# A change to a kernel

A Trainium2 kernel in raw Bass. Each change is traced through the code before it is run; then its result is given, and at the end why.

## The inputs

The reference program's inputs, by name, type and shape:

~~~text
L0_attn_x: float32 [16, 512, 256]
L0_attn_Wq: float32 [256, 256]
L0_attn_bq: float32 [256]
L0_attn_Wk: float32 [256, 256]
L0_attn_bk: float32 [256]
L0_attn_Wv: float32 [256, 256]
L0_attn_bv: float32 [256]
L0_attn_gamma: float32 [256]
L0_attn_beta: float32 [256]
L0_ffn_router_w: float32 [8, 256]
L0_ffn_experts_bias: float32 [8]
L0_ffn_w1: float32 [8, 256, 512]
L0_ffn_w3: float32 [8, 256, 512]
L0_ffn_w2: float32 [8, 512, 256]
L0_ffn_sw1: float32 [1, 256, 512]
L0_ffn_sw3: float32 [1, 256, 512]
L0_ffn_sw2: float32 [1, 512, 256]
~~~

## The kernel

This version passes the check below. Parts that the changes do not touch are left out, as marked.

~~~python
from contextlib import ExitStack
import concourse.bass as bass
from concourse import mybir
ALU = mybir.AluOpType
ACT = mybir.ActivationFunctionType
AX_X = mybir.AxisListType.X
F32 = mybir.dt.float32
R32 = mybir.dt.float32r
BF16 = mybir.dt.bfloat16
U32 = mybir.dt.uint32
I32 = mybir.dt.int32
P = 128
HIGH_BITS = 0xFFFFF000
MASKED = -float(2**32)
INFINITE = 2.0**127
# ... lines 16 to 22 left out
def await_(engine, sem, count):
    if not isinstance(count, int) or count > 0:
        engine.wait_ge(sem, count)
def chain(engine, sem, per_batch):
    at = [0, 0]
    def begin(batch):
        at[:] = [batch, 0]
    def mark(ins):
        at[1] += 1
        ins.then_inc(sem, 1)
    def link(ins):
        mark(ins)
        engine.wait_ge(sem, at[0] * per_batch + at[1])
    def end():
        assert at[1] == per_batch, tuple(at)
    return begin, mark, link, end
def attention_phase(nc, t, part_dram, xn_dram, expert_rows, plan):
    B, S, C = t["x"].shape
    H = 16
    D = C // H
    NT = S // P
    NC = C // P
# ... lines 45 to 59 left out
    with ExitStack() as ctx:
        def sb(name, shape, dt=F32):
            return ctx.enter_context(nc.sbuf_tensor(name, shape, dt))
# ... lines 63 to 70 left out
        zeros = sb("zeros", [P, NT, C])
        bv_b = sb("bv_b", [P, C])
        rbias_b = sb("rbias_b", [P, E])
        one = sb("one", [1, 1])
        bcol = sb("bcol", [P, 2 * NC])
        wqk = [sb(f"wqk_{s}", [P, NC, 2 * NC, P], R32) for s in "hl"]
        wv = [sb(f"wv_{s}", [P, NC, C + E], R32) for s in "hl"]
        x_sb, xn = sb("x_sb", [P, NT, C]), sb("xn", [P, NT, C])
        ln_a, ln_q, ln_t = sb("ln_a", [P, NT, C]), sb("ln_q", [P, NT, C]), sb("ln_t", [P, NT, C])
        lanes = sb("lanes", [P, NT, 16])
        brow, browp = ln_q[0:1, 0:2].rearrange("p t c -> p (t c)"), ln_q[0:1, 2:4].rearrange("p t c -> p (t c)")
# ... lines 82 to 87 stand in the diff
        xhl = sb("xhl", [P, 2, NC, S], R32)
        qf, r1 = sb("qf", [P, 2 * NC, S]), sb("r1", [P, 2 * NC, S])
        parts = sb("parts", [P, 3, 2 * NC, S], BF16)
        tri = r1[:, 0, 0:P]
        vtmp = sb("vtmp", [P, NT, C])
        q_aug = [sb(f"q_aug{i}", [P, H, S], BF16) for i in range(2)]
        k_aug = [sb(f"k_aug{i}", [P, H, S], BF16) for i in range(2)]
        v_aug = [sb(f"v_aug{i}", [P, NT, H, 32]) for i in range(2)]
        mx = sb("mx", [P, NT, H])
        nm = sb("nm", [P, 2, NT, 2, HH], BF16)
        negT = sb("negT", [2 * HH, 2, S], BF16)
# ... lines 99 to 104 left out
        pick, scan = sb("pick", [P, 2, GT, E]), sb("scan", [P, GT, E])
        both, bothb = sb("both", [P, GT, E]), sb("bothb", [P, GT + 1, E], BF16)
        first_of = sb("first_of", [P, 2, GT])
        countdown, carry, carry_i = sb("countdown", [P, E]), sb("carry", [P, E]), sb("carry_i", [P, E], I32)
        region, small, small_i = sb("region", [P, E]), sb("small", [P, 3, E]), sb("small_i", [P, E], I32)
        trib, ones = sb("trib", [P, P], BF16), sb("ones", [P, P], BF16)
        chunk_at_i, chunk_at = sb("chunk_at_i", [P, CHUNKS], I32), sb("chunk_at", [P, CHUNKS])
        after = sb("after", [P, CHUNKS, E - 1])
        chunk_f = sb("chunk_f", [P, 2, CHUNKS])
        s_ps = [ps(f"s_ps{i}", [P, S]) for i in range(2)]
        st_ps = [ps(f"st_ps{i}", [P, S]) for i in range(2)]
# ... lines 116 to 130 stand in the diff
            [sem(f"{n}{i}") for i in range(2)] for n in (
                "qk_written", "aug_loaded", "nm_ready", "neg_ps", "neg_out", "neg_stored", "neg_loaded", "row_in",
                "scattered"))
        AUG_DMAS = 2 * NPAIR + 2
        s_units = []
        for half_ in range(2):
            for q in reversed(range(NT)):
                keys = P * (q + 1)
                heads = S // keys
                s_units += [(q, h, heads, keys) for h in range(HH * half_, HH * (half_ + 1), heads)]
        st_units = []
        for g in range(GROUPS):
            for j in range(NT):
                heads = S // (S - P * j)
                st_units += [(g, j, h, heads) for h in range(0, GH, heads)]
        NU = len(s_units)
        NU2 = NU // 2
        assert len(st_units) == NU and NU % 4 == 0
        first_unit = {(g, j): min(u for u, v in enumerate(st_units) if v[:2] == (g, j))
                      for g in range(GROUPS) for j in range(NT)}
        last_unit = {(g, j): max(u for u, v in enumerate(st_units) if v[:2] == (g, j))
                     for g in range(GROUPS) for j in range(NT)}
        NPV = GROUPS * NT
        AT_NEG = (26, 2)
# ... lines 155 to 176 stand in the diff
        AT_RANK_LAST = 10
        AT_SLOT_LAST = (12, 13)
        AT_TABLE = (15, 17, 19)
        def group_at(i):
            return (i - 2) // GB if i >= 2 and (i - 2) % GB == 0 and i < B else None
        def scattered_in(i):
            if i == B - 1:
                return list(range(B - GB, B))
            return [i - 3] if 3 <= i < B - 1 else []
        def unit_view(bank, heads, width):
            return bank[:, 0:heads * width].rearrange("p (h k) -> p h k", h=heads)
# ... lines 188 to 194 left out
        def _(sp):
            end_reg = ctx.enter_context(sp.register("end"))
            wst = qf[:].rearrange("p a (c n) -> p a c n", c=NC)
            sp.dma_start(wst[:, 0], t["wq"].rearrange("(c p) n -> p c n", p=P)).then_inc(w_in, 16)
            sp.dma_start(wst[:, 1], t["wk"].rearrange("(c p) n -> p c n", p=P)).then_inc(w_in, 16)
            sp.dma_start(wst[:, 2], t["wv"].rearrange("(c p) n -> p c n", p=P)).then_inc(w_in, 16)
            def load_x(b):
                sp.dma_start(x_sb[:], t["x"][b].rearrange("(t p) c -> p t c", p=P)).then_inc(x_in, 16)
            load_x(0)
            for dst, src in ((bv_b, t["bv"]), (rbias_b, t["rb"])):
                sp.dma_start(dst[:], src.rearrange("(a n) -> a n", a=1).to_broadcast([P, src.shape[0]])
                             ).then_inc(rows_in, 16)
            sp.dma_start(rw_sb[:], t["rw"]).then_inc(rows_in, 16)
# ... lines 208 to 214 stand in the diff
                await_(sp, xn_stored, 16 * (b + 1))
                sp.dma_start(xrow[:, b % 2], xn_dram[b].rearrange("(t p) c -> p t c", p=P)).then_inc(row_in[b % 2], 16)
            def fill_ends():
                await_(sp, table_ready, 1)
                for k in range(2):
                    await_(sp, scattered[k], 16 * 2 * NT * (B // 2))
                for e in range(E):
                    sp.reg_load(end_reg, carry_i[0:1, e:e + 1])
                    end = sp.snap(end_reg)
                    sp.dma_start(expert_rows[bass.ds(end, S), :].rearrange("(t p) c -> p t c", p=P), zeros[:]
                                 ).then_inc(filled, 16)
# ... lines 226 to 233 left out
            def store_masks(b):
                await_(sp, mk_out, b + 1)
# ... lines 236 to 254 left out
            def body(i, par, tail, attend, maxima, project, norm):
                if maxima:
                    await_(sp, st_scored, NU * i)
# ... lines 258 to 261 left out
                if project:
                    store_norm(i + 2)
                if norm and (not isinstance(i, int) or i + 4 < B):
                    await_(sp, a_ready, i + 4)
                    load_x(i + 4)
                if project:
# ... lines 268 to 270 left out
                if tail:
                    await_(sp, o_normed, GROUPS * i)
                    sp.dma_start(part_dram[i - 1].rearrange("(t p) c -> p t c", p=P), y[:]).then_inc(y_stored, 16)
                if project:
                    if attend:
                        await_(sp, st_scored, NU * i + NU2)
# ... lines 277 to 288 left out
            await_(sp, xn_stored, 16 * B)
            await_(sp, y_stored, 16 * B)
        @block.gpsimd
        def _(pool):
# ... lines 293 to 298 left out
            gp.affine_select(out=identf[:], in_=identf[:], compare_op=ALU.is_equal, fill=0.0, base=0,
                             pattern=[[-1, P]], channel_multiplier=1).then_inc(consts, 1)
            gp.affine_select(out=cmaskf[:, 0], in_=cmaskf[:, 0], compare_op=ALU.is_ge, fill=MASKED, base=0,
                             pattern=[[-1, P]], channel_multiplier=1).then_inc(consts, 1)
            gp.affine_select(out=cmaskf[:, 1], in_=cmaskf[:, 1], compare_op=ALU.is_ge, fill=MASKED, base=0,
# ... lines 304 to 321 left out
            def second(b, k):
                u = TILE_ORDER[k]
                await_(pool, qf_ready, 2 * NC * b + k + 1)
                gp.tensor_tensor(r1[:, u], qf[:, u], parts[:, 0, u], ALU.subtract).then_inc(r1_done, 1)
            def third(b, k):
                u = TILE_ORDER[k]
                await_(pool, b1_done, 2 * NC * b + k + 1)
                gp.tensor_tensor(parts[:, 2, u], r1[:, u], parts[:, 1, u], ALU.subtract).then_inc(b2_done, 1)
            quot_begin, _, quot, quot_end = chain(pool, chain_quot, 5)
            def quotient(b):
                quot_begin(b)
                wide = [P, NT, C]
                high_root, low_root, minus_reciprocal = (
                    sm[:, k].rearrange("p (t o) -> p t o", o=1).to_broadcast(wide) for k in (DH, DL, NRD))
                product = r1[:, 0:2].rearrange("p a (t c) -> p (a t) c", c=C)
                await_(pool, q_ready, b + 1)
                await_(pool, b1_done, 2 * NC * b)
                quot(gp.tensor_tensor(ln_t[:], ln_q[:], high_root, ALU.mult))
                quot(gp.tensor_tensor(ln_t[:], ln_t[:], ln_a[:], ALU.subtract))
                quot(gp.tensor_tensor(product, ln_q[:], low_root, ALU.mult))
                quot(gp.tensor_tensor(ln_t[:], ln_t[:], product, ALU.add))
                quot(gp.tensor_tensor(product, ln_t[:], minus_reciprocal, ALU.mult))
                quot_end()
                await_(pool, xn_stored, 16 * b)
                await_(pool, xt_ps, NC * b)
                gp.tensor_tensor(xn[:], ln_q[:], product, ALU.add).then_inc(normed, 1)
            await_(pool, rows_in, 16 * 5)
            def body(i, par, tail, attend, maxima, project, norm):
                for b in scattered_in(i):
                    scatter(b)
                if project:
# ... lines 353 to 355 left out
                if project:
                    third(i + 2, 1)
                if norm:
                    await_(pool, v1_ready, i + 4)
                    gp.tensor_tensor(sm[:, 2], sm[:, 1], half[:], ALU.pow).then_inc(s1_ready, 1)
                if project:
                    second(i + 2, 2)
                if project:
# ... lines 364 to 370 left out
        def _(act):
            fn = nc.scalar.activation
            def exps(b, u):
                g, j, h, heads = st_units[u]
                w = S - P * j
                await_(act, st_scored, NU * b + u + 1)
                if u == first_unit[g, j]:
                    await_(act, pv_done, NPV * b + NT * g + j - 1)
                fn(pT[:, j % 2, h:h + heads, 0:w], unit_view(st_ps[u % 2], heads, w), ACT.Exp).then_inc(exp_done, 1)
            def copy_out(b, g):
                await_(act, pv_done, NPV * b + NT * (g + 1))
                await_(act, o_ps, GROUPS * b + g - 1)
                fn(oTs[:, g % 2], oT[g % 2][:], ACT.Copy).then_inc(ot_copied, 1)
# ... lines 384 to 387 left out
            def x_high(b, c):
                await_(act, xt_ps, NC * b + c + 1)
                fn(xhl[:, 0, c], misc[1 - c][:], ACT.Copy).then_inc(xh_done, 1)
            def tile_out(b, k):
                u = TILE_ORDER[k]
                await_(act, qk_ps, 2 * NC * b + k + 1)
# ... lines 394 to 398 left out
                fn(qf[:, u], misc[K_BANK[k]][:], ACT.Relu, bias=bcol[:, u:u + 1], scale=scale).then_inc(qf_ready, 1)
            await_(act, bcol_ok, 1)
            def body(i, par, tail, attend, maxima, project, norm):
                for s in range(NU):
# ... lines 403 to 408 left out
                    if s == AT_RELU and maxima:
                        await_(act, v_out, NT * (i + 2))
                        await_(act, pv_done, NPV * i)
                        fn(v_aug[1 - par][:, :, :, 0:D], vtmp[:].rearrange("p t (h d) -> p t h d", h=H),
                           ACT.Relu).then_inc(vaug_done, 1)
                    if s in AT_X and project:
                        x_high(i + 2, AT_X.index(s))
                    if s in AT_K and project:
# ... lines 417 to 419 left out
                    if s == AT_MASK and project:
                        await_(act, mk_ps, i + 3)
                        await_(act, mk_stored, 16 * (i + 2))
                        fn(mkT[:], misc[1][0:2 * NT, 0:P // 2].bitcast(BF16), ACT.Copy).then_inc(mk_out, 1)
# ... lines 424 to 427 left out
                    if s == AT_SQUARE and norm:
                        await_(act, a_ready, i + 4)
                        fn(ln_t[:], ln_a[:], ACT.Square).then_inc(sq_done, 1)
# ... lines 431 to 434 left out
        def _(dve):
            vec = nc.vector
            _, setup_mark, setup, _ = chain(dve, setup_sem, 0)
# ... lines 438 to 455 left out
            for a in range(2):
                for c in range(NC):
                    src = wst[:, a, c].rearrange("p (t h d) -> p t d h", t=NC, h=HT)
                    hi, lo = (w[:, c, NC * a:NC * (a + 1)].rearrange("p t (d h) -> p t d h", h=HT) for w in wqk)
                    for tt in range(NC):
                        setup(vec.tensor_copy(hi[:, tt], src[:, tt]))
                        setup_mark(vec.tensor_tensor(lo[:, tt], src[:, tt], hi[:, tt].bitcast(F32), ALU.subtract))
            setup(vec.tensor_copy(wv[0][:, :, 0:C], wst[:, 2]))
            setup(vec.tensor_tensor(wv[1][:, :, 0:C], wst[:, 2], wv[0][:, :, 0:C].bitcast(F32), ALU.subtract))
            await_(dve, rows_in, 16 * 5)
            for a in range(2):
                vec.tensor_copy(browp[:, C * a:C * (a + 1)].rearrange("o (t d h) -> o t d h", t=NC, h=HT),
                                brow[:, C * a:C * (a + 1)].rearrange("o (t h d) -> o t d h", t=NC, h=HT)
                                ).then_inc(w_cut, 1)
            await_(dve, rw_ps, 1)
            rwp = misc[0][:, 0:NC * E].rearrange("p (c e) -> p c e", c=NC)
            setup(vec.tensor_copy(wv[0][:, :, C:C + E], rwp))
            vec.tensor_tensor(wv[1][:, :, C:C + E], rwp, wv[0][:, :, C:C + E].bitcast(F32), ALU.subtract
                              ).then_inc(rw_cut, 1)
# ... lines 475 to 481 stand in the diff
                t1 = tree1[:].rearrange("p t (a b) -> p t a b", b=4)
                do(vec.tensor_tensor(t1[:, :, 0], v[:, :, 0], v[:, :, 1], ALU.add))
                do(vec.tensor_tensor(t1[:, :, 1], v[:, :, 2], v[:, :, 3], ALU.add))
                fold4(t1[:, :, 0], t1[:, :, 1], final, do)
            def fold4(a, b, final, do):
                do(vec.tensor_tensor(tree2[:], a, b, ALU.add))
                t2 = tree2[:].rearrange("p t (a b) -> p t a b", b=2)
                do(vec.tensor_tensor(tree3[:], t2[:, :, :, 0], t2[:, :, :, 1], ALU.add))
                do(vec.tensor_tensor(final, tree3[:, :, 0], tree3[:, :, 1], ALU.add))
            def ln_mean(b):
                ln_begin(b)
                await_(dve, x_in, 16 * (b + 1))
                ln(vec.tensor_reduce(lanes[:], x_sb[:].rearrange("p t (k l) -> p t l k", l=16), AX_X, ALU.add))
            def ln_mean_fold(b):
# ... lines 496 to 501 stand in the diff
            def ln_var(b):
                await_(dve, sq_done, b + 1)
                ln(vec.tensor_reduce(lanes[:, :, 0:8], ln_t[:].rearrange("p t (w k) -> p t w k", k=C // 8), AX_X,
                                     ALU.add))
            def ln_var_fold(b):
                fold4(lanes[:, :, 0:4], lanes[:, :, 4:8], sm[:, SUM], ln)
                vec.tensor_scalar(sm[:, V1], sm[:, SUM], 1.0 / C, LN1_EPS, ALU.mult, ALU.add).then_inc(v1_ready, 1)
            s = [sm[:, k] for k in range(20)]
            def ln_root(b):
                await_(dve, s1_ready, b + 1)
                ln(vec.reciprocal(s[R0], s[S0]))
                ln(vec.tensor_tensor(s[Q1], s[V1], s[R0], ALU.mult))
                ln(vec.tensor_tensor(s[T1], s[Q1], s[S0], ALU.add))
                ln(vec.tensor_scalar(s[D1], s[T1], 0.5, None, ALU.mult))
                ln_mark(vec.reciprocal(s[R1], s[D1]))
                ln(vec.tensor_scalar(s[SH].bitcast(U32), s[D1].bitcast(U32), HIGH_BITS, None, ALU.bitwise_and))
            def ln_root_end(b):
                ln(vec.tensor_tensor(s[SL], s[D1], s[SH], ALU.subtract))
                ln(vec.tensor_tensor(s[REM], s[SH], s[SH], ALU.mult))
                ln(vec.tensor_tensor(s[T2], s[V1], s[REM], ALU.subtract))
                ln(vec.tensor_tensor(s[REM], s[SH], s[SL], ALU.mult))
                ln(vec.scalar_tensor_tensor(s[T3], s[REM], -2.0, s[T2], ALU.mult, ALU.add))
                ln(vec.tensor_tensor(s[T2], s[SL], s[SL], ALU.mult))
                ln(vec.tensor_tensor(s[REM], s[T3], s[T2], ALU.subtract))
                ln(vec.tensor_tensor(s[T3], s[REM], s[R1], ALU.mult))
                ln(vec.scalar_tensor_tensor(s[ROOT], s[T3], 0.5, s[D1], ALU.mult, ALU.add))
                ln_mark(vec.reciprocal(s[RD], s[ROOT]))
                ln(vec.tensor_scalar(s[DH].bitcast(U32), s[ROOT].bitcast(U32), HIGH_BITS, None, ALU.bitwise_and))
                ln_mark(vec.tensor_tensor(s[DL], s[ROOT], s[DH], ALU.subtract))
                ln(vec.tensor_scalar(s[NRD], s[RD], -1.0, None, ALU.mult))
            def ln_quotient(b):
                for i in range(NT):
                    last = vec.tensor_scalar(ln_q[:, i], ln_a[:, i], sm[:, RD, i:i + 1], None, ALU.mult)
                ln(last)
# ... lines 536 to 551 stand in the diff
                                  ).then_inc(xl_done, 1)
            def second_part(b, k):
                await_(dve, r1_done, 2 * NC * b + k + 1)
                u = TILE_ORDER[k]
                vec.tensor_copy(parts[:, 1, u], r1[:, u]).then_inc(b1_done, 1)
            def values_out(b, q):
                await_(dve, v_ps, NT * b + q + 1)
                if q == 0:
                    await_(dve, vaug_done, b)
                bank = misc[V_BANK[q]]
                vec.tensor_tensor(vtmp[:, q], bank[:, 0:C], bv_b[:], ALU.add)
                vec.tensor_tensor(logits[:, b, q], bank[:, C:C + E], rbias_b[:], ALU.add).then_inc(v_out, 1)
            def row_maximum(b, u):
                q, h, heads, keys = s_units[u]
                await_(dve, s_scored, NU * b + u + 1)
                vec.tensor_reduce(mx[:, q, h:h + heads], unit_view(s_ps[u % 2], heads, keys), AX_X, ALU.max
                                  ).then_inc(s_max, 2)
            def minus_maxima(b, tt):
# ... lines 570 to 572 left out
                neg(vec.tensor_scalar(nm[:, tt, :, 0], m, -1.0, None, ALU.mult))
                vec.scalar_tensor_tensor(nm[:, tt, :, 1], m, -1.0, nm[:, tt, :, 0], ALU.mult, ALU.subtract
                                         ).then_inc(nm_ready[tt], 1)
            def normalise(b, g):
                await_(dve, o_ps, GROUPS * b + g + 1)
                await_(dve, o_normed, GROUPS * b + g)
                om = misc[O_BANK[g]][:].rearrange("p (t h e) -> p t h e", t=NT, h=GH)
                vec.tensor_tensor(rsum[:], om[:, :, :, D], mq[:, b].rearrange("p (t o) -> p t o", o=1).to_broadcast(
                    [P, NT, GH]), ALU.add).then_inc(chain_norm, 1)
                await_(dve, chain_norm, 2 * (GROUPS * b + g) + 1)
                vec.reciprocal(rsum[:], rsum[:]).then_inc(chain_norm, 1)
                await_(dve, chain_norm, 2 * (GROUPS * b + g) + 2)
                yg = y[:, :, GH * D * g:GH * D * (g + 1)].rearrange("p t (h d) -> p t h d", h=GH)
                vec.tensor_tensor(yg, om[:, :, :, 0:D], rsum[:].rearrange("p t (h o) -> p t h o", o=1).to_broadcast(
                    [P, NT, GH, D]), ALU.mult).then_inc(o_normed, 1)
            route_begin, _, route, route_end = chain(dve, chain_route, 16)
# ... lines 589 to 597 left out
            def best_value(g, a):
# ... lines 599 to 602 left out
                route(vec.tensor_reduce(best, group_scores(g, a), AX_X, ALU.max))
                route(vec.tensor_tensor(scan[:], group_scores(g, a), each(best), ALU.is_equal))
            def best_expert(g, a):
                route(vec.tensor_tensor(scan[:], scan[:], across(countdown[:]), ALU.mult))
                route(vec.tensor_reduce(first_of[:, a], scan[:], AX_X, ALU.max))
            def first_pick(g):
                route(vec.tensor_tensor(pick[:, 0], across(countdown[:]), each(first_of[:, 0]), ALU.is_equal))
                route(vec.scalar_tensor_tensor(both[:], pick[:, 0], LOWEST, group_scores(g, 0), ALU.mult, ALU.add))
            def second_pick(g):
                route(vec.tensor_tensor(pick[:, 1], across(countdown[:]), each(first_of[:, 1]), ALU.is_equal))
                vec.tensor_tensor(bothb[:, 0:GT], pick[:, 0], pick[:, 1], ALU.add).then_inc(both_ready, 1)
            def group_ranks(g):
                await_(dve, ranks_ready, g + 1)
                counts = misc[0][:, 0:(GT + 1) * E].rearrange("p (t e) -> p t e", e=E)
                route(vec.tensor_tensor(both[:], counts[:, 0:GT], across(carry[:]), ALU.add))
                vec.tensor_tensor(carry[:], counts[:, GT], carry[:], ALU.add).then_inc(ranks_read, 1)
                await_(dve, ranks_read, g + 1)
            def group_slots(g):
                for a in range(2):
                    route(vec.tensor_tensor(scan[:], pick[:, a], both[:], ALU.mult))
                    route(vec.tensor_reduce(plan["slot_f"][:, a, GT * g:GT * (g + 1)], scan[:], AX_X, ALU.add))
# ... lines 624 to 643 left out
            _, table_mark, table, _ = chain(dve, chain_table, 0)
            sizes, gaps = small[:, 2], plan["gaps"][:]
            def table_sizes():
                table_mark(vec.tensor_copy(carry_i[:], carry[:]))
                table(vec.tensor_scalar(small[:, 0], carry[:], float(S - 1), None, ALU.add))
# ... lines 649 to 652 left out
                table(vec.tensor_tensor(sizes, small[:, 0], region[:], ALU.subtract))
                table_mark(vec.tensor_scalar(gaps, sizes, -1.0, float(STRIDE), ALU.mult, ALU.add))
                table(vec.tensor_copy(small[:, 0], sizes))
            def table_ends():
                cur, reach = 0, 1
                while reach < E:
                    table_mark(vec.tensor_copy(small[:, 1 - cur, 0:reach], small[:, cur, 0:reach]))
                    table(vec.tensor_tensor(small[:, 1 - cur, reach:], small[:, cur, reach:],
                                            small[:, cur, 0:E - reach], ALU.add))
                    cur, reach = 1 - cur, 2 * reach
                assert cur == 1
            def table_chunks():
# ... lines 665 to 669 left out
                table(vec.tensor_reduce(chunk_f[:, 0], after[:], AX_X, ALU.add))
                table(vec.tensor_tensor(after[:], after[:], skips, ALU.mult))
                table(vec.tensor_reduce(chunk_f[:, 1], after[:], AX_X, ALU.add))
                table(vec.tensor_tensor(chunk_f[:, 1], chunk_f[:, 1], chunk_at[:], ALU.add))
# ... lines 674 to 676 left out
            def body(i, par, tail, attend, maxima, project, norm):
                for s in range(NU):
# ... lines 679 to 685 left out
                    if project:
# ... lines 687 to 694 left out
                    if group_at(i) is not None:
                        if project:
                            route_group(group_at(i), s, AT_BEST, AT_SLOT)
# ... lines 698 to 700 left out
                        if s == AT_TABLE[0]:
                            table_sizes()
                        if s == AT_TABLE[1]:
                            table_ends()
                        if s == AT_TABLE[2]:
                            table_chunks()
                    if attend:
                        if s == AT_NORMALISE[0]:
                            await_(dve, y_stored, 16 * i)
                            normalise(i, 0)
                        if s == AT_NORMALISE[1]:
# ... lines 712 to 722 stand in the diff
                            ln_var(i + 3)
                        if s == AT_NORM[4]:
                            ln_var_fold(i + 3)
                        if s == AT_NORM[5]:
                            ln_root(i + 3)
                        if s == AT_NORM[6]:
                            ln_root_end(i + 3)
                        if s == AT_NORM[7]:
# ... lines 731 to 741 stand in the diff
        @block.tensor
        def _(pe):
            mm, tp = nc.tensor.matmul, nc.tensor.transpose
            await_(pe, consts_dve, 1)
            await_(pe, rows_in, 16 * 5)
            for c in range(NC):
                last = tp(misc[0][:, E * c:E * (c + 1)], rw_sb[:, P * c:P * (c + 1)], identf[0:E, 0:E])
            last.then_inc(rw_ps, 1)
            await_(pe, w_cut, 2)
            for u in range(2 * NC):
                last = mm(misc[1][:, u:u + 1], browp[0:1, P * u:P * (u + 1)], one[:], start=True, stop=True)
# ... lines 753 to 759 left out
            def transposes(b, c):
                for i in range(NT):
                    last = tp(misc[1 - c][:, P * i:P * (i + 1)], xn[:, i, P * c:P * (c + 1)], identf[:])
                last.then_inc(xt_ps, 1)
            def project_tile(b, k):
                u = TILE_ORDER[k]
                for c in range(NC):
                    last = three(misc[K_BANK[k]][:], [w[:, c, u] for w in wqk], [xhl[:, a, c] for a in range(2)],
                                 c == 0, c == NC - 1)
                last.then_inc(qk_ps, 1)
            def values(b, q):
                for c in range(NC):
                    last = three(misc[V_BANK[q]][:, 0:C + E], [xhl[:, a, c, P * q:P * (q + 1)] for a in range(2)],
# ... lines 773 to 778 stand in the diff
                if u % NU2 == 0:
                    await_(pe, aug_loaded[u // NU2], 16 * AUG_DMAS * (b + 1))
                await_(pe, s_max, 2 * NU * b + 2 * (u - 1))
                q, h0, heads, keys = s_units[u]
                v = unit_view(s_ps[u % 2], heads, keys)
                for n in range(heads):
                    mm(v[:, n], q_aug[par][0:ROWS_S, h0 + n, P * q:P * (q + 1)], k_aug[par][0:ROWS_S, h0 + n, 0:keys],
                       start=True, stop=False)
                    last = mm(v[:, n, keys - P:keys], identb[:], cmask[:, 0], start=False, stop=True)
                last.then_inc(s_scored, 1)
# ... lines 789 to 794 left out
            def column_scores(b, par, u):
                if u % NU2 == 0:
                    await_(pe, neg_loaded[u // NU2], 16 * (b + 1))
                await_(pe, exp_done, NU * b + u - 1)
# ... lines 799 to 805 left out
                last.then_inc(st_scored, 1)
            def weigh(b, par, g, j):
                if (g, j) == (0, 0):
                    await_(pe, vaug_done, b + 1)
                await_(pe, exp_done, NU * b + last_unit[g, j] + 1)
                if j == 0:
                    await_(pe, ot_copied, GROUPS * b + g - 1)
# ... lines 813 to 816 left out
                last.then_inc(pv_done, 1)
            def output_rows(b, g):
                await_(pe, ot_copied, GROUPS * b + g + 1)
                for i in range(NT):
                    last = tp(misc[O_BANK[g]][:, P * i:P * (i + 1)], oTs[:, g % 2, P * i:P * (i + 1)], identf[:])
                last.then_inc(o_ps, 1)
# ... lines 823 to 831 left out
            def body(i, par, tail, attend, maxima, project, norm):
                for s in range(NU):
                    b = i + 2
                    if s == AT_NEG[1] and attend:
                        if tail:
                            await_(pe, o_normed, GROUPS * i - 1)
                        else:
                            await_(pe, v_out, NT * (i + 2) - 1)
                        maxima_rows(i, 1)
                    if s == AT_ROWS[3] and tail:
                        await_(pe, v_out, NT * (min(i + 2, B) if isinstance(i, int) else i + 2))
                        await_(pe, o_normed, GROUPS * i - 2)
                        if group_at(i - 1) is not None:
                            await_(pe, ranks_read, group_at(i - 1) + 1)
# ... lines 846 to 852 stand in the diff
                        if s == AT_X[1]:
                            await_(pe, o_normed, GROUPS * i)
                            transposes(b, 1)
                        if s == AT_K[0]:
                            await_(pe, xl_done, NC * (b + 1))
                            project_tile(b, 0)
# ... lines 859 to 871 stand in the diff
                            await_(pe, qf_ready, 2 * NC * b + 3)
                        await_(pe, o_normed, GROUPS * i)
                        if group_at(i) is not None and not project:
                            await_(pe, ranks_read, group_at(i) + 1)
# ... lines 876 to 882 stand in the diff
                        if s == AT_V[0]:
                            await_(pe, qf_ready, 2 * NC * b + 3)
                            await_(pe, o_normed, GROUPS * i + 1)
# ... lines 886 to 891 stand in the diff
                        if project:
                            await_(pe, v_out, NT * b + 1)
                        await_(pe, o_normed, GROUPS * i + 1)
                        output_rows(i, 1)
                    if project:
                        if s == AT_V[2]:
                            await_(pe, v_out, NT * b + 2)
                            values(b, 2)
                        if s == AT_V[3]:
                            await_(pe, v_out, NT * b + 1)
                            await_(pe, o_normed, GROUPS * i + 2)
                            values(b, 3)
                    if s == AT_ROWS[2] and attend:
                        if project:
# ... lines 906 to 910 left out
                    if group_at(i) is not None and project and s == AT_RANK:
                        await_(pe, v_out, NT * (b + 1))
                        await_(pe, o_normed, GROUPS * i + 2)
                        ranks(group_at(i))
                    if group_at(i) is not None and not project and s == AT_RANK_LAST:
                        await_(pe, o_normed, GROUPS * i)
# ... lines 917 to 928 left out
def ffn_phase(nc, t, part_dram, xn_dram, expert_rows, plan, out):
    B, S, C = t["x"].shape
    E, _, HID = t["w1"].shape
    NT, NC, NH = S // P, C // P, HID // P
# ... lines 933 to 939 left out
    with ExitStack() as ctx:
        def sb(name, shape, dt=F32):
            return ctx.enter_context(nc.sbuf_tensor(name, shape, dt))
# ... lines 943 to 972 left out
        (w_high, w_low, xr_in, xt_ps, xh_done, xl_done, gu_ready, silu_done, h_done, hh_done, hl_done, y_ready, y_out,
         y_stored, stored, gate_chain, exp_ready, consts, final_chain, final_done, params_in, norm_in, res_in,
         sum_ready, res_ready, row_sums, mean_ready, centred, vs_done, out_chain, y_scaled, norm_read,
         norm_stored, placed) = [sem(n) for n in (
             "w_high w_low xr_in xt_ps xh_done xl_done gu_ready silu_done h_done hh_done hl_done y_ready y_out "
             "y_stored stored gate_chain exp_ready consts final_chain final_done params_in norm_in res_in "
# ... lines 979 to 1004 left out
        def _(sp):
# ... lines 1006 to 1024 left out
            def load_x(n, src):
                if not known(n) or n:
                    sp.wait_ge(xt_ps, NC * n)
# ... lines 1028 to 1044 left out
            def store_result(r):
                sp.wait_ge(y_out, r + 1)
                sp.dma_start(expert_results[bass.ds(r * S, S), :].rearrange("(t p) c -> p t c", p=P), yo[:]
                             ).then_inc(y_stored, 16)
# ... lines 1049 to 1091 left out
        def _(pool):
# ... lines 1093 to 1097 left out
            gp.affine_select(out=ident[:], in_=ident[:], compare_op=ALU.is_equal, fill=0.0, base=0,
                             pattern=[[-1, P]], channel_multiplier=1).then_inc(consts, 1)
            def cut_low(k, par, pieces=range(PIECES)):
                for q in pieces:
                    high, low, raw = piece(q, par)
                    pool.wait_ge(w_high, k * PIECES + (q + 1))
                    gp.tensor_tensor(low, raw, high.bitcast(F32), ALU.subtract).then_inc(w_low, 1)
# ... lines 1105 to 1113 left out
            def norm_sum(pair):
                pool.wait_ge(norm_in, 32 * pair)
                gp.tensor_tensor(out_sum, out_sum, out_y, ALU.add).then_inc(sum_ready, 1)
            def norm_beta(pair):
                pool.wait_ge(res_in, 16 * pair)
                gp.tensor_tensor(out_res, out_res, beta_b[:].rearrange("p (o c) -> p o c", o=1).to_broadcast(
                    [P, NT, C]), ALU.add).then_inc(res_ready, 1)
            def norm_root(pair):
                pool.wait_ge(vs_done, pair)
                gp.tensor_tensor(outs[2], vs[:], fixed[:, 0], ALU.mult).then_inc(out_chain, 1)
                pool.wait_ge(out_chain, 8 * pair - 7)
                gp.tensor_tensor(outs[3], outs[2], fixed[:, 1], ALU.add).then_inc(out_chain, 1)
# ... lines 1126 to 1128 left out
                gp.tensor_tensor(outs[5], outs[4], outs[4], ALU.mult).then_inc(out_chain, 1)
                pool.wait_ge(out_chain, 8 * pair - 4)
                gp.tensor_tensor(outs[6], outs[5], outs[3], ALU.mult).then_inc(out_chain, 1)
                pool.wait_ge(out_chain, 8 * pair - 3)
                gp.tensor_tensor(outs[5], outs[6], fixed[:, 3], ALU.mult).then_inc(out_chain, 1)
                pool.wait_ge(out_chain, 8 * pair - 2)
                gp.tensor_tensor(outs[6], outs[5], fixed[:, 4], ALU.add).then_inc(out_chain, 1)
                pool.wait_ge(out_chain, 8 * pair - 1)
                gp.tensor_tensor(outs[8], outs[6], outs[4], ALU.mult).then_inc(out_chain, 1)
            def norm_end(pair):
# ... lines 1139 to 1141 left out
                gp.tensor_tensor(out_whole, out_y, out_res, ALU.add).then_inc(norm_read, 1)
# ... lines 1143 to 1156 left out
            pool.wait_ge(y_stored, 16 * CHUNKS)
# ... lines 1158 to 1160 left out
        def _(act):
# ... lines 1162 to 1173 left out
            def x_high(n, par):
                for c in range(NC):
                    act.wait_ge(xt_ps, NC * n + c + 1)
                    fn(xc[par][:, 0, c], xt[:, c], ACT.Copy).then_inc(xh_done, 1)
# ... lines 1178 to 1210 left out
            def copy_result(r):
                act.wait_ge(y_ready, r + 1)
                if not known(r) or r:
                    act.wait_ge(y_stored, 16 * r)
# ... lines 1215 to 1228 left out
        def _(dve):
            vec = nc.vector
            _, _, link, _ = chain(dve, gate_chain, 0)
            def tile(n, par, m):
# ... lines 1233 to 1235 left out
                vec.tensor_tensor(hf[:, m % 2], sil[:, m % 2], gu[m % 2][:, 1], ALU.mult).then_inc(h_done, 1)
                dve.wait_ge(hh_done, NH * n + m + 1)
                vec.tensor_tensor(hid[par][1][:, m], hf[:, m % 2], hid[par][0][:, m].bitcast(F32), ALU.subtract
                                  ).then_inc(hl_done, 1)
            def x_low(n, par):
                for c in range(NC):
                    dve.wait_ge(xh_done, NC * n + c + 1)
                    vec.tensor_tensor(xc[par][:, 1, c], xt[:, c], xc[par][:, 0, c].bitcast(F32), ALU.subtract
                                      ).then_inc(xl_done, 1)
            def add_shared(c):
# ... lines 1246 to 1248 left out
                vec.tensor_tensor(at, yp[:], at, ALU.add).then_inc(y_out, 1)
            def norm_centre(pair):
                dve.wait_ge(sum_ready, pair)
                vec.tensor_reduce(outs[0], out_sum, AX_X, ALU.add).then_inc(row_sums, 1)
                dve.wait_ge(mean_ready, pair)
                for i in range(NT):
                    last = vec.scalar_tensor_tensor(out_y[:, i], out_sum[:, i], sm2[:, 1, i:i + 1], gamma_b[:],
                                                    ALU.add, ALU.mult)
# ... lines 1257 to 1264 left out
            def complete(c, k):
# ... lines 1266 to 1270 left out
                for i in range(NT):
                    at = acc[:, c % ACC, i]
                    last = vec.scalar_tensor_tensor(at, got[:, c % GOT, k, i],
                                                    gate[:, 3 + k, NT * c + i:NT * c + i + 1], at,
                                                    ALU.mult, ALU.add)
# ... lines 1276 to 1289 left out
            link(vec.tensor_tensor(gate[:, 0], plan["best"][:, 1], plan["best"][:, 0], ALU.subtract))
            dve.wait_ge(exp_ready, 1)
            link(vec.tensor_scalar(gate[:, 2], gate[:, 1], 1.0, None, ALU.add))
            link(vec.reciprocal(gate[:, 3], gate[:, 2]))
            link(vec.tensor_tensor(gate[:, 4], gate[:, 1], gate[:, 3], ALU.mult))
            x_low(0, 0)
            at = plan["slot_f"][:]
            for e in range(1, E):
                link(vec.tensor_scalar(passed[:], plan["slot_f"][:], float(region_rows(B * S, S) * e),
                                       plan["gaps"][:, e - 1:e], ALU.is_ge, ALU.mult))
                link(vec.tensor_tensor(place_f[:], at, passed[:], ALU.subtract))
# ... lines 1301 to 1309 left out
        def _(pe):
            mm, tp = nc.tensor.matmul, nc.tensor.transpose
            PRODUCTS = ((0, 0), (0, 1), (1, 0))
            def transposes(n):
                pe.wait_ge(xr_in, 16 * (n + 1))
                if not known(n) or n:
                    pe.wait_ge(xl_done, NC * n)
                for c in range(NC):
                    for i in range(NT):
                        last = tp(xt[:, c, P * i:P * (i + 1)], xr[:, i, P * c:P * (c + 1)], ident[:])
                    last.then_inc(xt_ps, 1)
# ... lines 1321 to 1343 left out
            def routed_step(r, par, begins, ends):
                pe.wait_ge(w_low, PIECES * r + 4)
                pe.wait_ge(xl_done, NC * (r + 1))
# ... lines 1347 to 1353 left out
            def shared_step(n, par, c):
                wpar = CHUNKS % 2
                pe.wait_ge(w_low, PIECES * (CHUNKS + 1))
                pe.wait_ge(xl_done, NC * (n + 1))
# ... lines 1358 to 1368 left out
def program(nc, t, out):
    B, S, C = t["x"].shape
    E, NT = t["rw"].shape[0], S // P
# ... lines 1372 to 1403 left out
~~~

## The check

Each version is built for the chip and then run in the instruction-level simulator with its race detector on. The run must end, and the outputs must be finite and agree with the reference within bounds. A version can fail by a data race, a semaphore race, a deadlock, NaN or inf, wrong values, a read of memory that it has not written, or a refusal by the build. The simulator fills memory that was never written with NaN and refuses most reads of bytes that still belong to an earlier tile.

## Change 1, to the kernel above

~~~diff
--- before.py
+++ after.py
@@ -82,6 +82,8 @@
         rw_sb = ln_t[0:E, 0]
         tree1, tree2, tree3 = sb("tree1", [P, NT, 8]), sb("tree2", [P, NT, 4]), sb("tree3", [P, NT, 2])
         sm = sb("sm", [P, 20, NT])
+        mlanes, msum = sb("mlanes", [P, NT, 16]), sb("msum", [P, NT])
+        mtree1, mtree2, mtree3 = sb("mtree1", [P, NT, 8]), sb("mtree2", [P, NT, 4]), sb("mtree3", [P, NT, 2])
         msk, mq = sb("msk", [P, NT]), sb("mq", [P, B, NT])
         mk = sb("mk", [P, 2, NT], BF16)
         mkT = sb("mkT", [2 * NT, P], BF16)
@@ -116,15 +118,15 @@
         misc = [ps(f"misc{i}", [P, 512]) for i in range(2)]
         oT = [ps(f"oT{i}", [P, 512]) for i in range(2)]
         (w_in, rows_in, consts, consts_dve, w_cut, rw_ps, rw_cut, setup_sem, bcol_ps, bcol_ok, pads, x_in,
-         a_ready, sq_done, v1_ready, s1_ready, xn_ready, xt_ps, xh_done, xl_done, xn_stored, cleared,
+         a_ready, sq_done, v1_ready, s1_ready, mk_ready, xt_ps, xh_done, xl_done, xn_stored, cleared,
          qk_ps, qf_ready, r1_done, b1_done, b2_done, v_ps, v_out, vaug_done, mk_ps, mk_out,
          mk_stored, s_scored, s_max, st_scored, exp_done, pv_done, ot_copied, o_ps, o_normed,
-         y_stored, chain_ln, chain_neg, chain_norm, chain_quot, q_ready, normed,
+         y_stored, chain_ln, chain_neg, chain_norm, chain_quot, chain_mask, q_ready, normed,
          both_ready, ranks_ready, ranks_read, routes_ready, table_ready, chain_route, chain_table, filled) = [sem(n) for n in (
              "w_in rows_in consts consts_dve w_cut rw_ps rw_cut setup_sem bcol_ps bcol_ok pads x_in a_ready "
-             "sq_done v1_ready s1_ready xn_ready xt_ps xh_done xl_done xn_stored cleared qk_ps "
+             "sq_done v1_ready s1_ready mk_ready xt_ps xh_done xl_done xn_stored cleared qk_ps "
              "qf_ready r1_done b1_done b2_done v_ps v_out vaug_done mk_ps mk_out mk_stored s_scored s_max "
-             "st_scored exp_done pv_done ot_copied o_ps o_normed y_stored chain_ln chain_neg chain_norm chain_quot "
+             "st_scored exp_done pv_done ot_copied o_ps o_normed y_stored chain_ln chain_neg chain_norm chain_quot chain_mask "
              "q_ready normed both_ready ranks_ready ranks_read routes_ready table_ready chain_route chain_table "
              "filled").split()]
         qk_written, aug_loaded, nm_ready, neg_ps, neg_out, neg_stored, neg_loaded, row_in, scattered = (
@@ -155,22 +157,23 @@
         AT_ROWS = (22, 29, 37, 4)
         AT_X = (5, 7)
         AT_K = (10, 11, 15, 17)
-        AT_MASK = 13
+        AT_MASK = 20
         AT_V = (26, 27, 31, 32)
         AT_COPY = (14, 24, 34, 0)
         AT_NEG_OUT = (24, 1)
         AT_RELU = 4
-        AT_SQUARE = 9
+        AT_SQUARE = 8
         AT_NORMALISE = (23, 29, 40, 5)
         AT_X_LOW = (5, 8)
         AT_SECOND = (11, 13, 17, 23)
         AT_V_OUT = (26, 28, 31, 33)
-        AT_NORM = (1, 2, 3, 14, 15, 18, 20, 24, 26, 41, 42)
+        AT_NORM = (35, 37, 2, 11, 12, 18, 20, 25, 27)
+        AT_MASKS = (13, 14, 16)
         K_BANK, V_BANK, O_BANK = (1, 0, 0, 1), (0, 1, 1, 0), (0, 0, 1, 0)
         S0, V1, R0, Q1, T1, D1, R1, SH, SL, REM, T2, T3, ROOT, RD, NRD, DH, DL, SUM, MEAN = (
             2, 1, 0, 3, 4, 5, 6, 7, 8, 9, 10, 11, 12, 13, 14, 15, 16, 17, 18)
         TILE_ORDER = [t_ + NC * w for t_ in range(NC) for w in range(2)]
-        AT_BEST = (4, 6, 9, 10, 12, 16)
+        AT_BEST = (0, 1, 3, 30, 31, 33)
         AT_RANK = 36
         AT_SLOT = (38, 39)
         AT_BEST_LAST = (2, 3, 4, 5, 6, 7)
@@ -208,7 +211,7 @@
             sp.dma_start(brow[:, 0:C], t["bq"].rearrange("(a n) -> a n", a=1)).then_inc(rows_in, 16)
             sp.dma_start(brow[:, C:2 * C], t["bk"].rearrange("(a n) -> a n", a=1)).then_inc(rows_in, 16)
             def store_norm(b):
-                await_(sp, xn_ready, b + 1)
+                await_(sp, normed, b + 1)
                 sp.dma_start(xn_dram[b].rearrange("(t p) c -> p t c", p=P), xn[:]).then_inc(xn_stored, 16)
             def fetch(b):
                 await_(sp, scattered[b % 2], 16 * 2 * NT * (b // 2))
@@ -475,7 +478,7 @@
             await_(dve, bcol_ps, 1)
             vec.tensor_scalar(bcol[:, 0:NC], misc[1][:, 0:NC], float(D) ** -0.5, None, ALU.mult)
             vec.tensor_copy(bcol[:, NC:2 * NC], misc[1][:, NC:2 * NC]).then_inc(bcol_ok, 1)
-            ln_begin, ln_mark, ln, ln_end = chain(dve, chain_ln, 40)
+            ln_begin, ln_mark, ln, ln_end = chain(dve, chain_ln, 31)
             neg_begin, _, neg, neg_end = chain(dve, chain_neg, 2)
             def fold(src16, final, do):
                 v = src16.rearrange("p t (a b) -> p t a b", b=4)
@@ -496,6 +499,7 @@
                 fold(lanes[:], sm[:, SUM], ln)
             def ln_centre(b):
                 ln(vec.tensor_scalar(sm[:, MEAN], sm[:, SUM], 1.0 / C, None, ALU.mult))
+                await_(dve, normed, b)
                 for i in range(NT):
                     last = vec.tensor_scalar(ln_a[:, i], x_sb[:, i], sm[:, MEAN, i:i + 1], None, ALU.subtract)
                 last.then_inc(a_ready, 1)
@@ -536,16 +540,24 @@
             def ln_quotient_bits(b):
                 vec.tensor_scalar(ln_q[:].bitcast(U32), ln_q[:].bitcast(U32), HIGH_BITS, None, ALU.bitwise_and
                                   ).then_inc(q_ready, 1)
+            mask_begin, mask_mark, mask, mask_end = chain(dve, chain_mask, 9)
             def ln_masks(b):
+                mask_begin(b)
                 await_(dve, normed, b + 1)
-                ln(vec.tensor_reduce(lanes[:], xn[:].rearrange("p t (k l) -> p t l k", l=16), AX_X, ALU.add))
+                mask(vec.tensor_reduce(mlanes[:], xn[:].rearrange("p t (k l) -> p t l k", l=16), AX_X, ALU.add))
+            def ln_masks_fold(b):
+                v, t1, t2 = (x[:].rearrange("p t (a b) -> p t a b", b=w) for x, w in ((mlanes, 4), (mtree1, 4), (mtree2, 2)))
+                mask(vec.tensor_tensor(t1[:, :, 0], v[:, :, 0], v[:, :, 1], ALU.add))
+                mask(vec.tensor_tensor(t1[:, :, 1], v[:, :, 2], v[:, :, 3], ALU.add))
+                mask(vec.tensor_tensor(mtree2[:], t1[:, :, 0], t1[:, :, 1], ALU.add))
+                mask(vec.tensor_tensor(mtree3[:], t2[:, :, :, 0], t2[:, :, :, 1], ALU.add))
+                mask(vec.tensor_tensor(msum[:], mtree3[:, :, 0], mtree3[:, :, 1], ALU.add))
             def ln_masks_end(b):
-                fold(lanes[:], sm[:, SUM], ln)
-                ln(vec.tensor_scalar(msk[:], sm[:, SUM], 0.0, None, ALU.not_equal))
+                mask(vec.tensor_scalar(msk[:], msum[:], 0.0, None, ALU.not_equal))
                 await_(dve, mk_ps, b)
-                ln_mark(vec.tensor_scalar(mq[:, b], msk[:], 0.0, INFINITE, ALU.is_equal, ALU.mult))
-                ln_mark(vec.tensor_scalar(mk[:, 0], msk[:], 1.0, None, ALU.mult))
-                vec.tensor_scalar(mk[:, 1], msk[:], 1.0, -MASKED, ALU.subtract, ALU.mult).then_inc(xn_ready, 1)
+                mask_mark(vec.tensor_scalar(mq[:, b], msk[:], 0.0, INFINITE, ALU.is_equal, ALU.mult))
+                mask_mark(vec.tensor_scalar(mk[:, 0], msk[:], 1.0, None, ALU.mult))
+                vec.tensor_scalar(mk[:, 1], msk[:], 1.0, -MASKED, ALU.subtract, ALU.mult).then_inc(mk_ready, 1)
             def x_low(b, c):
                 await_(dve, xh_done, NC * b + c + 1)
                 vec.tensor_tensor(xhl[:, 1, c], misc[1 - c][:], xhl[:, 0, c].bitcast(F32), ALU.subtract
@@ -712,11 +724,10 @@
                             normalise(i, 1)
                         if s == AT_NORMALISE[2]:
                             normalise(i, 2)
+                    if i == -3 and s == 0:
+                        ln_mean(0)
+                        ln_mean_fold(0)
                     if norm:
-                        if s == AT_NORM[0]:
-                            ln_mean(i + 3)
-                        if s == AT_NORM[1]:
-                            ln_mean_fold(i + 3)
                         if s == AT_NORM[2]:
                             ln_centre(i + 3)
                         if s == AT_NORM[3]:
@@ -731,11 +742,20 @@
                             ln_quotient(i + 3)
                         if s == AT_NORM[8]:
                             ln_quotient_bits(i + 3)
-                        if s == AT_NORM[9]:
-                            ln_masks(i + 3)
-                        if s == AT_NORM[10]:
-                            ln_masks_end(i + 3)
                             ln_end()
+                    if 0 <= i + 4 < B:
+                        if s == AT_NORM[0]:
+                            ln_mean(i + 4)
+                        if s == AT_NORM[1]:
+                            ln_mean_fold(i + 4)
+                    if project:
+                        if s == AT_MASKS[0]:
+                            ln_masks(i + 2)
+                        if s == AT_MASKS[1]:
+                            ln_masks_fold(i + 2)
+                        if s == AT_MASKS[2]:
+                            ln_masks_end(i + 2)
+                            mask_end()
                 if maxima:
                     neg_end()
             iterations(dve, body)
@@ -773,6 +793,7 @@
                                  [w[:, c] for w in wv], c == 0, c == NC - 1)
                 last.then_inc(v_ps, 1)
             def mask_rows(b):
+                await_(pe, mk_ready, b + 1)
                 tp(misc[1][0:2 * NT, 0:P // 2].bitcast(BF16), mk[:].rearrange("p a t -> p (a t)"), identb[:]
                    ).then_inc(mk_ps, 1)
             def row_scores(b, par, u):
@@ -846,7 +867,7 @@
                         output_rows(i - 1, 3)
                     if project:
                         if s == AT_X[0]:
-                            await_(pe, xn_ready, b + 1)
+                            await_(pe, normed, b + 1)
                             await_(pe, neg_out[1], i + 1)
                             await_(pe, v_out, NT * b)
                             transposes(b, 0)
@@ -859,13 +880,13 @@
                         if s == AT_K[1]:
                             project_tile(b, 1)
                         if s == AT_MASK:
-                            await_(pe, qf_ready, 2 * NC * b + 1)
+                            await_(pe, qf_ready, 2 * NC * b + 4)
                             mask_rows(b)
                         if s == AT_K[2]:
                             await_(pe, qf_ready, 2 * NC * b + 2)
                             project_tile(b, 2)
                         if s == AT_K[3]:
-                            await_(pe, mk_out, b + 1)
+                            await_(pe, qf_ready, 2 * NC * b + 1)
                             project_tile(b, 3)
                     if s == AT_ROWS[0] and attend:
                         if project:
@@ -876,7 +897,7 @@
                         output_rows(i, 0)
                     if s == AT_NEG[0] and maxima:
                         if project:
-                            await_(pe, qf_ready, 2 * NC * b + 4)
+                            await_(pe, mk_out, b + 1)
                         await_(pe, neg_out[1], i + 1)
                         maxima_rows(i + 1, 0)
                     if project:
@@ -886,6 +907,7 @@
                             values(b, 0)
                         if s == AT_V[1]:
                             await_(pe, qf_ready, 2 * NC * b + 4)
+                            await_(pe, mk_out, b + 1)
                             await_(pe, neg_out[0], i + 2)
                             values(b, 1)
                     if s == AT_ROWS[1] and attend:
~~~

### Trace

1. Hunks in order.
 - Buffers `mlanes`, `msum`, `mtree1..3` are added.
 - Semaphore `xn_ready` becomes `mk_ready`, and `chain_mask` is added.
 - `AT_MASK` 13→20, `AT_SQUARE` 9→8, `AT_NORM` has nine entries, `AT_MASKS` is new, and `AT_BEST` moves.
 - `store_norm` waits on `normed`.
 - The `ln` chain goes 40→31.
 - `ln_centre` gains `await_(dve, normed, b)`.
 - The mask work gets its own chain of 9, in three functions.
 - DVE body: the mean runs one iteration ahead and the masks one iteration later.
 - PE: `mask_rows` waits on `mk_ready`, and the waits at X[0], MASK, K[3], NEG[0] and V[1] change.

2. Names. Both tuple and string have `s1_ready mk_ready xt_ps` and `chain_quot chain_mask q_ready`. The string pieces keep their trailing spaces, so the order matches. One semaphore more. Bytes per partition with NT=4: 256+16+128+64+32 = 496; the total cannot be formed because buffer lines are left out.

3. Chain counts. The removed `ln` marks are one reduce, five in `fold`, `not_equal` and two `ln_mark`, which is 9; 40−9=31. The new chain has reduce 1, `ln_masks_fold` 5, `not_equal` 1 and two marks, also 9. Both end assertions hold.

4. Does the `at` state survive the split? First trip i=-3: s=0 runs `ln_mean(0)` (begin 0) and its fold, s=2 centre(0), s=27 `ln_end`, s=35 `ln_mean(1)` begins batch 1. At i=-2, centre(1) continues with base 31. Middle i=3: batch 6 ends at 27, batch 7 begins at 35. Last: i=B-5 starts batch B-1, and i=B-4 finishes it; there i+4=B fails the condition. Every batch has exactly one mean.

5. Shapes. `mlanes` with w=4 gives [P,4,4,4]; `mtree1` with w=4 gives [P,4,2,4]; `mtree2` with w=2 gives [P,4,2,2]. `msum` is [P,NT], as are `mtree3[:, :, 0]` and `msk`. All are fp32 SBUF, legal on VectorE.

6. x_sb: `ln_mean(i+4)` at s=35 waits for x_in 16*(i+5). SP loads batch i+4 after `a_ready` i+4, raised by centre(i+3) at s=2. Ahead of it SP waits `normed` i+3, satisfied by the preceding iteration's quotient. Only one load is in flight, so the x_in count is unambiguous. The load overwrites x_sb after both readers of batch i+3 have finished.

7. Early overwrite of `lanes` and SUM. Batch i+4's mean at s=35/37 follows the variance reduce and fold of batch i+3 at s=11/12, whose links have been waited. SUM is then read by centre in the next iteration, behind a link. No lost value.

8. ln_a, ln_q, ln_t and sm. Formerly DVE waited for `normed` in the mask step, before the next centre. Now is Pool's quotient(b-1) finished before DVE rewrites ln_a? The added `await_(dve, normed, b)` in centre requires exactly it. ACT's Square writes ln_t after `a_ready`, hence after that wait. ln_q at s=25 and DH, DL, NRD at s=20 also come later. Ordered.

9. xn is the riskier buffer. DVE reads batch b in iteration b-2 at s=13; Pool's quotient(b+1) belongs to that same iteration. Its final write of xn has no wait on `mk_ready`. However it begins with `await_(pool, q_ready, b + 2)` in these terms, and `ln_quotient_bits(b+1)` raises that at s=27. Between them the link after the mask reduce has waited for the read to complete. The other readers are covered by `xn_stored` and `xt_ps`.

10. Can `normed` at DVE s=2 block for ever? Quotient(i+2) in Pool's body i-1 needs q_ready from s=27, b1_done of batch i+1 from s=23, the store of batch i+1 and its transposes. All belong to iteration i-1 or earlier. Lines 364 to 370, which hold Pool's call, are left out, but no printed need points past s=2.

11. Bank misc[1], PE order in a project iteration:
 - s=5 transposes(0), after neg_out[1] and v_out.
 - s=10 K[0], after xl_done.
 - s=17 K[3], now after qf_ready +1, which is K[0]'s evacuation.
 - s=20 mask, after qf_ready +4, which is K[3]'s evacuation.
 - s=26 maxima rows, after `mk_out` b+1.
 - s=27 V[1], after `mk_out` and neg_out[0].
 At i=-2, where maxima is false, V[1]'s own mk_out wait serves. The bank has one user at a time. misc[0] keeps K[1], K[2], rows and V[0] with unchanged waits.

12. First use at i=-2: transposes no longer wait for a DVE mask step. DVE's setup reads of misc precede the q_ready that leads to normed, and links lie between, so the setup data has been read.

13. mk. PE now reads under `mk_ready` b+1 (DVE s=16, PE s=20). DVE rewrites mk after `mk_ps` b. The marked mk[:,0] write completes before the final one, since the Trainium skill ("PSUM — Partial Sum Buffer") calls the VectorE queue strict FIFO and ties an instruction's increment to its completion. mq[:, b] is written two iterations before normalise reads it.

14. Cycle through the mask at s=20? PE needs ACT's K[3] from s=17 and DVE from s=16. ACT at s=20 needs PE's mask. NEG[0] at s=26 needs ACT at s=20. SP's `store_masks` now fires later; its place is left out. If it precedes the y store, DVE needs y_stored only at s=23, still after s=20. A half-1 `neg_loaded` wait belongs to unit 22, also behind the mask slot. No printed edge runs backwards.

15. Pow chain: v1_ready at s=12. Pool reaches pow after third(i+2,1), which needs b1_done from s=13. DVE wants s1_ready at s=18, and r1_done 3 at s=17 follows pow. Forward everywhere. Square at ACT s=8 needs centre at s=2, and DVE takes sq_done at s=11.

16. Routing at s=0: i=2 reads logits of batches up to i+1, assuming GB=4. The latest was written in iteration i-1 at s=33, and waited DVE links at s=35/37 and normalise at s=40 follow it. Rank at 36 comes after second_pick at 33; slots at 38/39 are unchanged. `both`, `pick` and `scan` are not shared with the mask buffers. The lines calling the pieces are left out.

17. Weighing: counts agree, each moved bank wait has its substitute, and every moved edge points forward. The riskiest new access is the mask reduce of xn beside Pool's next quotient, closed by `await_(pool, q_ready, b + 1)`. What remains is hidden placement in SP and Pool (a possible deadlock) and the unseen space total. A pass is forecast.

Verdict before the run: it passes the check (chance of passing: 85 in 100).

### Result

The version passed the check. It also gave the right result on a Trainium2 chip.

## Why change 1 passed

A near version failed with a data race:

~~~text
PsumBankConflict: PSUM bank conflict (core 0): Activation READ(misc1) and the earlier PE WRITE(misc1) both use PSUM bank 5, partitions 0-31, and nothing orders them: the earlier instruction is PE instruction #51 and engine Activation is only synchronized with PE instructions through #39.
Prior Instruction I-8712 :  PE Matmult out=[dt.float32@misc1_set:[[512, 128], [1, 264]]] in=[dt.float32r@wv_h_set+264:[[528, 128], [1, 264]], dt.float32r@xhl_set+1664:[[2048, 128], [1, 128]]] start_tensor_calc=False stop_tensor_calc=True tile_size=(128, 128) tile_position=(0, 0)  update:S[v_ps]++1
[cut]
~~~

From that version to this one:

~~~diff
--- before.py
+++ after.py
@@ -908,4 +908,5 @@
                         if s == AT_V[1]:
                             await_(pe, qf_ready, 2 * NC * b + 4)
+                            await_(pe, mk_out, b + 1)
                             await_(pe, neg_out[0], i + 2)
                             values(b, 1)
~~~

The easiest place to break is bank `misc[1]`. `mask_rows` now runs at slot 20 (`AT_MASK = 20`), after `project_tile(b, 3)` at 17, and ACT copies the mask out with `fn(mkT[:], misc[1][0:2 * NT, 0:P // 2].bitcast(BF16), ACT.Copy)`. PE writes that bank again in `values(b, 1)` at 27, since `V_BANK` is `(0, 1, 1, 0)`. The new `await_(pe, mk_out, b + 1)` under `if s == AT_V[1]:` orders the two.

The near version lacks only that line. The message prints the PE write: `xhl_set+1664` is 1024 + 512 + 128 (low part, c = 1, q = 1) and `wv_h_set+264` is c = 1, with 264 columns and `S[v_ps]++1`: the last matmul of `values(b, 1)`. The ACT instruction is not printed; it is likely the mask copy. Where `maxima` holds, the wait at `AT_NEG[0]` = 26 already covers slot 27. The likely place is therefore the prologue, i = -2, with project true and maxima false.

`qf_ready` +4 does not help, because that evacuation precedes the mask. In the old kernel `project_tile(b, 3)` waited on `mk_out` before any values. The rule, that two engines must be ordered per PSUM bank and quadrant, is in the message and in the Trainium skill's PSUM page.

The trace in hindsight. The forecast was right. Step 11 decided it: it follows `misc[1]` in PE order and says that at i=-2 "V[1]'s own mk_out wait serves", which is the line the near version lacks. Step 17 instead ranks the mask reduce of `xn` as the riskiest access; that access is sound, but no failing run shown isolates it. No conclusion is false, but step 11's account of the banks is incomplete: `maxima_rows(i, 1)` at 2 also writes `misc[1]`, and so do `values(b, 2)` at 31 and `output_rows(i, 2)` at 37, since `V_BANK[2]` and `O_BANK[2]` are 1, so not all of the rows are in `misc[0]`, and `transposes(b, 1)` at 7, `values(b, 3)` and `ranks` belong to `misc[0]`. Step 10 rested on Pool's unseen call of `quotient`, step 14 on the unseen place of `store_masks`, step 16 on GB=4 and unseen routing calls, and step 11 on the bodies of `maxima_rows` and the flags. The passing run settles the possible deadlock and the space total of step 17 for this build.

To carry over. When a PSUM use is moved later between other users of its bank, check that the next writer waits for its evacuation in prologue iterations too, where a wait guarded by another stage's flag is skipped.
